# A change to a kernel

A Trainium2 kernel in raw Bass. Each change is traced through the code before it is run; then its result is given, and at the end why.

## The inputs

From the reference program:

~~~python
kernel_name = 'mk_xattn_ffn_d2_seqx_r8_58e187'
~~~

The reference program's inputs, by name, type and shape:

~~~text
x: float32 [32, 64, 256]
ctx_1024: float32 [32, 64, 128]
L0_xattn_Wq: float32 [256, 256]
L0_xattn_bq: float32 [256]
L0_xattn_Wk: float32 [128, 256]
L0_xattn_bk: float32 [256]
L0_xattn_Wv: float32 [128, 256]
L0_xattn_bv: float32 [256]
L0_xattn_Wkv_dca: float32 [128, 512]
L0_xattn_bkv_dca: float32 [512]
L0_xattn_qn_w: float32 [16]
L0_xattn_qn_b: float32 [16]
L0_xattn_kn_w: float32 [16]
L0_xattn_kn_b: float32 [16]
L0_xattn_kn_dca_w: float32 [16]
L0_xattn_kn_dca_b: float32 [16]
L0_xattn_Wo: float32 [256, 256]
L0_xattn_bo: float32 [256]
L0_ffn_gate_w: float32 [256, 768]
L0_ffn_up_w: float32 [256, 768]
L0_ffn_down_w: float32 [768, 256]
L0_ffn_gate_scale: float32 [768]
L0_ffn_up_scale: float32 [768]
L0_ffn_down_scale: float32 [256]
L1_xattn_Wq: float32 [256, 2048]
L1_xattn_Wk: float32 [128, 2048]
L1_xattn_Wv: float32 [128, 2048]
L1_xattn_Wo: float32 [2048, 256]
L1_xattn_gq: float32 [128]
L1_xattn_gk: float32 [128]
L1_ffn_w_gating: float32 [2, 256, 1024]
L1_ffn_w_linear: float32 [1024, 256]
~~~

## The kernel

This version passes the check below. Parts that the changes do not touch are left out, as marked.

~~~python
from contextlib import ExitStack
import numpy as np
import concourse.bass as bass
from concourse import mybir
F32 = mybir.dt.float32
F32R = mybir.dt.float32r
BF16 = mybir.dt.bfloat16
U32 = mybir.dt.uint32
U16 = mybir.dt.uint16
ALU = mybir.AluOpType
ACT = mybir.ActivationFunctionType
AX = mybir.AxisListType
P = 128
B, S, D, CD = 32, 64, 256, 128
ROWS = B * S
NT = ROWS // P
KD = D // P
PER = P // S
H = 16
LN_EPS = 1e-5
# ... lines 21 to 29 left out
J0 = I0 // P
GT = 4
GR = GT * P
NG = NT // GT
DH = 128
RMS_EPS = 1e-5
SCALE1 = DH ** -0.5
HC = 4
NC = H // HC
I1 = 1024
J1 = I1 // P
W0_COLS = KD * 2 * I0 + J0 * D
W1_COLS = KD * H * DH + H * DH
# ... lines 43 to 48 stand in the diff
RSQRT_MAGIC = float(0x5F3759DF)
def after(eng, sem, count):
    if isinstance(count, int) and count <= 0:
        return
    eng.wait_ge(sem, count)
def run_steps(eng, first, loop_first, loop_last, last, unroll, step):
    for i in range(first, loop_first):
        step(i, i % unroll)
    with eng.Fori(loop_first, loop_last - unroll + 1, unroll) as reg:
        for k in range(unroll):
            step(reg + k, (loop_first + k) % unroll)
    for i in range(loop_last, last):
        step(i, i % unroll)
def run_units(eng, step, tile):
# ... lines 63 to 85 left out
def live(i, n):
    return not isinstance(i, int) or 0 <= i < n
def build(nc, A, out):
    x_dram = A["x"].rearrange("b s d -> (b s) d").rearrange("(t p) d -> p t d", p=P)
    out_dram = out.rearrange("b s d -> (b s) d").rearrange("(t p) d -> p t d", p=P)
    ctx_rows = A["ctx_1024"].rearrange("b s d -> (b s) d")
    ctx_dram = ctx_rows.rearrange("(t p) d -> t p d", p=P)
    dup_dram = ctx_rows.rearrange("(t two s) d -> t s two d", two=PER, s=S)
    root = ExitStack()
    with root:
        def sb(stack, name, shape, dt=F32):
            return stack.enter_context(nc.sbuf_tensor(name, shape, dt))
        def sem(name):
            return root.enter_context(nc.semaphore(name))
        bank = [root.enter_context(nc.psum_tensor(f"bank{k}", [P, 512], F32)) for k in range(8)]
        x_sb = sb(root, "x_sb", [P, NT, D])
        ident = sb(root, "ident", [P, P])
        ones_col = sb(root, "ones_col", [P, 1])
        three_half = sb(root, "three_half", [P, 1])
# ... lines 105 to 112 stand in the diff
        down_sc = sb(root, "down_sc", [P, D])
        gq_gk = sb(root, "gq_gk", [P, 2])
        w2 = sb(root, "w2", [P, W2_COLS], BF16)
        w2_gu = w2[:, 0:KD * 2 * I1].rearrange("p (k s n) -> p k s n", k=KD, s=2)
        w2_down = w2[:, KD * 2 * I1:W2_COLS].rearrange("p (j n) -> p j n", j=J1)
# ... lines 118 to 121 left out
        w1_hi = sb(root, "w1_hi", [P, W1_COLS], F32R)
        w1_lo = sb(root, "w1_lo", [P, W1_COLS], F32R)
        w1_q = [w[:, 0:KD * H * DH].rearrange("p (k n) -> p k n", k=KD) for w in (w1_hi, w1_lo)]
        w1_k = [w[:, KD * H * DH:W1_COLS] for w in (w1_hi, w1_lo)]
# ... lines 126 to 131 left out
        c_xhat = sb(root, "c_xhat", [P, 2, D])
# ... lines 133 to 164 left out
        oT = sb(sa, "oT", [P, KD, P])
        sa.close()
        xT_hi = sb(root, "xT_hi", [P, KD, ROWS], F32R)
        xT_lo = sb(root, "xT_lo", [P, KD, ROWS], F32R)
        sf = ExitStack()
# ... lines 170 to 175 stand in the diff
        hid_lo = sb(sf, "hid_lo", [P, 2, GR], F32R)
        y_tmp = sb(sf, "y_tmp", [P, 2, D])
        sf.close()
# ... lines 179 to 186 stand in the diff
        c_ctx = sb(sc, "c_ctx", [P, 2, CD])
        c_dup = sb(sc, "c_dup", [P, 2, PER, CD])
        c_dup_hi = sb(sc, "c_dup_hi", [P, 2, PER, CD], F32R)
        c_dup_lo = sb(sc, "c_dup_lo", [P, 2, PER, CD], F32R)
        c_cT_hi = sb(sc, "c_cT_hi", [P, 2, P], F32R)
# ... lines 192 to 195 left out
        k_sq = sb(sc, "k_sq", [P, HC, DH])
        k_sc = sb(sc, "k_sc", [P, 2, HC, DH])
# ... lines 198 to 226 left out
        x_in, w_in, bias_in = sem("x_in"), sem("w_in"), sem("bias_in")
# ... lines 228 to 230 left out
        rs = sem("row_rstd_steps")
# ... lines 232 to 244 left out
        o_done, o_evac, y_done = sem("o_done"), sem("o_evac"), sem("y_done")
        x_biased, x_updated = sem("x_biased"), sem("x_updated")
        stored = sem("stored")
        cent_ready, sum_ready, max_ready, shifted = sem("cent_ready"), sem("sum_ready"), sem("max_ready"), sem("shifted")
        row_steps = sem("row_steps")
# ... lines 250 to 260 stand in the diff
        c_ctx_in = [sem("c_ctx_in0"), sem("c_ctx_in1")]
        c_dup_in = [sem("c_dup_in0"), sem("c_dup_in1")]
        g_ready, sums_set = sem("g_ready"), sem("sums_set")
        c_xhat_ready, cxT_done, cxT_hi, cxT_lo = sem("c_xhat_ready"), sem("cxT_done"), sem("cxT_hi"), sem("cxT_lo")
# ... lines 265 to 282 left out
        d_rounded_y, d_updated = sem("d_rounded_y"), sem("d_updated")
        k_bank = (bank[1], bank[7])
        block = root.enter_context(nc.Block())
        A_FIRST, A_LOOP0, A_LOOP1, A_LAST = -1, 5, NT - 1, NT + 3
# ... lines 287 to 299 stand in the diff
                eng.wait_ge(done, base + n + 1)
                eng.tensor_tensor(tmp, tmp, half, ALU.mult).then_inc(done, 1)
                eng.wait_ge(done, base + n + 2)
                eng.tensor_tensor(tmp, three_half[:, :].to_broadcast(tmp.shape), tmp, ALU.subtract).then_inc(done, 1)
                eng.wait_ge(done, base + n + 3)
                eng.tensor_tensor(y, y, tmp, ALU.mult).then_inc(done, 1)
        def first_guess(eng, done, base, half, var_sum, scale, eps, y):
            eng.tensor_scalar(half, var_sum, scale * 0.5, eps * 0.5, ALU.mult, ALU.add).then_inc(done, 1)
            eng.tensor_scalar(y, var_sum, scale, eps, ALU.mult, ALU.add).then_inc(done, 1)
            eng.wait_ge(done, base + 2)
# ... lines 310 to 315 stand in the diff
            else:
                bits, exponent = U16, 0x7F80
# ... lines 318 to 334 stand in the diff
            sp.dma_start(wraw[:, 0:D], A["L0_xattn_Wk"]).then_inc(w_in, 16)
            sp.dma_start(wraw[:, D:2 * D], A["L0_xattn_Wv"]).then_inc(w_in, 16)
            sp.dma_start(wraw[:, 2 * D:4 * D], A["L0_xattn_Wkv_dca"]).then_inc(w_in, 16)
            sp.dma_start(wraw[:, 4 * D:6 * D].rearrange("p (k n) -> p k n", k=KD),
                         A["L0_xattn_Wq"].rearrange("(k p) n -> p k n", p=P)).then_inc(w_in, 16)
            sp.dma_start(wo0[:, :, :], A["L0_xattn_Wo"].rearrange("(k p) n -> p k n", p=P)).then_inc(w_in, 16)
            n = 0
            def bias(dst, src):
                nonlocal n
                sp.dma_start(dst, src).then_inc(bias_in, 16)
                n += 1
            bias(bo_bc[:, :], A["L0_xattn_bo"].partition_broadcast(P))
            bias(bqk[:, 0, :], A["L0_xattn_bq"].partition_broadcast(P))
            bias(ln_w[:, 0, :], A["L0_xattn_qn_w"].partition_broadcast(P))
# ... lines 349 to 363 left out
            for s, name in enumerate(("L0_ffn_gate_w", "L0_ffn_up_w")):
                sp.dma_start(w0_raw[:, 0:KD * 2 * I0].rearrange("p (k s n) -> p k s n", k=KD, s=2)[:, :, s, :],
                             A[name].rearrange("(k p) n -> p k n", p=P)).then_inc(w0_in, 16)
            sp.dma_start(w0_raw[:, KD * 2 * I0:W0_COLS].rearrange("p (j n) -> p j n", j=J0),
                         A["L0_ffn_down_w"].rearrange("(j p) n -> p j n", p=P)).then_inc(w0_in, 16)
            sp.dma_start(gate_sc[:, :], A["L0_ffn_gate_scale"].rearrange("(j p) -> p j", p=P),
                         allow_slow_non_contiguous=True).then_inc(sc_in, 16)
            sp.dma_start(up_sc[:, :], A["L0_ffn_up_scale"].rearrange("(j p) -> p j", p=P),
                         allow_slow_non_contiguous=True).then_inc(sc_in, 16)
            sp.dma_start(down_sc[:, :], A["L0_ffn_down_scale"].partition_broadcast(P)).then_inc(sc_in, 16)
            def step(i, k):
                t = i + 1
                if live(t, NT):
                    after(sp, xT_done, t - 1)
# ... lines 378 to 394 stand in the diff
            def load(t, par):
                sp.dma_start(c_ctx[:, par, :], ctx_dram[t]).then_inc(c_ctx_in[par], 16)
                for copy in range(2):
                    sp.dma_start(c_dup[copy * S:(copy + 1) * S, par, :, :], dup_dram[t]).then_inc(c_dup_in[par], 16)
            load(0, 0)
            load(1, 1)
            for t in range(2, NT):
                sp.wait_ge(cT_done, t - 1)
                sp.wait_ge(dup_ready, t - 1)
                load(t, t % 2)
            for g in range(NG):
                rows = slice(GT * g, GT * (g + 1))
                sp.wait_ge(d_updated, GT * (g + 1))
                sp.dma_start(out_dram[:, rows, :], x_sb[:, rows, :]).then_inc(stored, 16)
            sp.wait_ge(stored, NG * 16)
        @block.gpsimd
        def _(pool):
            pool.memset(ident[:, :], 0.0).then_inc(consts, 1)
# ... lines 413 to 415 left out
            pool.affine_select(out=ident[:, :], in_=ident[:, :], compare_op=ALU.not_equal, fill=1.0,
                               base=0, pattern=[[-1, P]], channel_multiplier=1).then_inc(consts, 1)
# ... lines 418 to 423 left out
            pool.wait_ge(x_in, 16)
            def step(i, k):
# ... lines 426 to 433 left out
                if live(t, NT):
# ... lines 435 to 437 left out
                    base = NEWT_N * t
# ... lines 439 to 453 left out
                if live(c, W0_CHUNKS):
                    pool.wait_ge(magic_steps, 2 * c + 2)
                    cols = bass.ds(c * W_CHUNK, W_CHUNK)
# ... lines 457 to 461 left out
            def step(g, j, par):
                u = J0 * g + j
                cols = bass.ds(u * W_CHUNK, W_CHUNK)
# ... lines 465 to 485 left out
            def tile(t, tp):
                pool.wait_ge(dup_hi, t + 1)
                pool.tensor_tensor(c_dup_lo[:, tp, :, :], c_dup[:, tp, :, :], c_dup_hi[:, tp, :, :].bitcast(F32), ALU.subtract).then_inc(dup_ready, 1)
            run_units(pool, step, tile)
            def rounded(t, k):
                pool.wait_ge(d_magic, 2 * (t + 1))
                pool.tensor_tensor(d_xhat[:, k, :], d_xhat[:, k, :], d_rnd[:, k, :], ALU.add).then_inc(d_rounded, 1)
                pool.wait_ge(d_rounded, t + 1)
                pool.tensor_tensor(d_xhat[:, k, :], d_xhat[:, k, :], d_rnd[:, k, :], ALU.subtract).then_inc(d_xhat_ready, 1)
            for t in range(GT):
                rounded(t, t % 2)
            def hidden8(u, par):
                pool.wait_ge(hid_added, u + 1)
                after(pool, d_down_done, u - 1)
                pool.tensor_tensor(hid8[:, par, :], hid_r[:, par, :], h_rnd[:, par, :], ALU.subtract).then_inc(hid8_ready, 1)
# ... lines 501 to 506 left out
            run_groups(pool, J1, 0, step)
            hidden8(NG * J1 - 1, 1)
        @block.vector
        def _(dve):
            dve.wait_ge(w_hi_ready, 3)
            main = wraw[:, 0:2 * D].rearrange("p (h two d) -> p two h d", two=2, d=HD0)
            dve.tensor_tensor(wkv_lo[:, :, 0, :].rearrange("p s (h d) -> p s h d", d=HD0), main,
                              wkv_hi[:, :, 0, :].bitcast(F32).rearrange("p s (h d) -> p s h d", d=HD0), ALU.subtract).then_inc(w_lo_ready, 1)
            dve.tensor_tensor(wkv_lo[:, :, 1, :], wraw[:, 2 * D:4 * D].rearrange("p (s n) -> p s n", s=2),
                              wkv_hi[:, :, 1, :].bitcast(F32), ALU.subtract).then_inc(w_lo_ready, 1)
            dve.tensor_tensor(wq_lo[:, :, :], wraw[:, 4 * D:6 * D].rearrange("p (k n) -> p k n", k=KD),
                              wq_hi[:, :, :].bitcast(F32), ALU.subtract).then_inc(w_lo_ready, 1)
            dve.wait_ge(consts, 4)
# ... lines 520 to 526 stand in the diff
                par = k % 2
                nxt = (k + 1) % 2
                t = i + 1
                if live(t, NT):
                    after(dve, xT_done, t - 1)
                    dve.tensor_scalar(a_xhat[:, nxt, :], x_sb[:, t, :], row_stats[:, t, 0:1], row_rstd[:, t, :],
                                      ALU.subtract, ALU.mult).then_inc(xhat_ready, 1)
                t = i
                if live(t, NT):
                    base = LN_N * t
# ... lines 537 to 539 left out
                    dve.tensor_tensor(flat, bank[1][:, :], bqk[:, :, :].rearrange("p s n -> p (s n)"), ALU.add).then_inc(ln_steps, 1)
                    dve.wait_ge(ln_steps, base + 1)
                    dve.tensor_reduce(qk_mean[:, :], qk_cent[:, :, :], AX.X, ALU.add).then_inc(ln_steps, 1)
                    dve.wait_ge(ln_steps, base + 2)
                    dve.tensor_scalar(qk_mean[:, :], qk_mean[:, :], 1.0 / HD0, None, ALU.mult).then_inc(ln_steps, 1)
                    dve.wait_ge(ln_steps, base + 3)
                    dve.tensor_tensor(qk_cent[:, :, :], qk_cent[:, :, :],
                                      qk_mean[:, :].unsqueeze(2).to_broadcast([P, 2 * H, HD0]), ALU.subtract).then_inc(cent_ready, 1)
                t = i - 2
                if live(t, NT):
                    dve.wait_ge(exp_ready, 2 * t + 2)
                    dve.tensor_reduce(ssum[:, 0, :], prob[:, par, :, 0:MAIN], AX.X, ALU.add).then_inc(sum_ready, 1)
                    dve.tensor_reduce(ssum[:, 1, :], prob[:, par, :, MAIN:S], AX.X, ALU.add).then_inc(sum_ready, 1)
# ... lines 553 to 556 left out
                if live(t, NT):
                    base = LN_N * t + 3
# ... lines 559 to 563 left out
                if live(t, NT):
                    dve.wait_ge(s_group, GRP * (t + 1))
                    for c in range(2):
                        half = bank[5 + c][:, :].rearrange("p (h s) -> p h s", s=S)
# ... lines 568 to 577 left out
                if live(t, NT):
                    dve.wait_ge(max_ready, 4 * (t + 1))
                    after(dve, pt_done, t - 1)
                    for c in range(2):
                        half = bank[5 + c][:, :].rearrange("p (h s) -> p h s", s=S)
                        hh = slice(c * H // 2, (c + 1) * H // 2)
                        for seg, (lo, hi) in enumerate(((0, MAIN), (MAIN, S))):
                            dve.tensor_tensor(prob[:, nxt, hh, lo:hi], half[:, :, lo:hi],
                                              smax[:, seg, hh].unsqueeze(2).to_broadcast([P, H // 2, hi - lo]),
                                              ALU.subtract).then_inc(shifted, 1)
                t = i - 3
                if live(t, NT):
                    dve.wait_ge(y_done, t + 1)
                    dve.wait_ge(x_biased, t + 1)
                    dve.tensor_tensor(x_sb[:, t, :], bank[1][:, 0:D], x_sb[:, t, :], ALU.add).then_inc(x_updated, 1)
                    dve.wait_ge(x_updated, t + 1)
                    dve.bn_stats(row_bn[:, t, :], x_sb[:, t, :]).then_inc(row_steps, 1)
                t = i + 1
                if live(t, NT):
                    dve.wait_ge(xT_hi_ready, 3 * (t + 1))
                    after(dve, v_done, t - 1)
                    dve.tensor_tensor(a_xT_lo[:, nxt, :, :], bank[0][:, 0:D].rearrange("p (k n) -> p k n", k=KD),
                                      a_xT_hi[:, nxt, :, :].bitcast(F32), ALU.subtract).then_inc(xT_lo_ready, 1)
                    for seg, (lo, hi) in enumerate(((0, MAIN), (MAIN, S))):
                        for cp in range(2):
                            keys = bank[0][:, D:D + P].rearrange("p (b s) -> p b s", b=PER)[:, :, lo:hi]
                            dve.tensor_tensor(a_cT_lo[:, nxt, seg, :, cp, lo:hi], keys,
                                              a_cT_hi[:, nxt, seg, :, cp, lo:hi].bitcast(F32), ALU.subtract).then_inc(xT_lo_ready, 1)
                t = i
                if live(t, NT):
                    dve.wait_ge(v_done, t + 1)
                    after(dve, o_done, t - 1)
                    for b in range(PER):
                        for odd in range(2):
                            half = slice(odd * S, (odd + 1) * S)
                            place = v_blk[half, par, b, :, :].rearrange("p j (r w) -> p j r w", w=VSTEP)[:, :, :, odd * HD0:(odd + 1) * HD0]
                            src = bank[2][half, b * D:(b + 1) * D].rearrange("p (j r two d) -> p two j r d", j=2, two=2, d=HD0)[:, odd]
                            bsrc = bv[half, :].rearrange("p (j r two d) -> p two j r d", j=2, two=2, d=HD0)[:, odd]
                            dve.tensor_tensor(place, src, bsrc, ALU.add).then_inc(v_ready, 1)
                c = i + 1
# ... lines 618 to 628 stand in the diff
                                  ALU.subtract, ALU.mult).then_inc(f_xhat_ready, 1)
            def transposed_lo(t, k):
                dve.wait_ge(fT_hi, t + 1)
# ... lines 632 to 663 stand in the diff
                dve.tensor_tensor(w2[:, cols], w2_raw[:, cols], rnd[:, par, :], ALU.subtract).then_inc(w2_ready, 1)
            def group_output(g):
                for b in range(2):
                    if b == 0:
                        dve.wait_ge(down_done, J0 * (g + 1))
                    after(dve, f_updated, GT * g + 2 * b)
                    two = bank[4 + b][:, :].rearrange("p (r n) -> p r n", r=2)
                    rows = x_sb[:, bass.ds(GT * g + 2 * b, 2), :]
                    dve.tensor_tensor(y_tmp[:, :, :], two, down_sc[:, :].unsqueeze(1).to_broadcast([P, 2, D]), ALU.mult).then_inc(f_scaled, 1)
                    dve.wait_ge(f_scaled, 2 * g + b + 1)
                    dve.tensor_tensor(rows, y_tmp[:, :, :], rows, ALU.add).then_inc(f_updated, 2)
                    dve.wait_ge(f_updated, GT * g + 2 * b + 2)
                    for r in range(2):
                        dve.bn_stats(row_bn[:, GT * g + 2 * b + r, :], x_sb[:, GT * g + 2 * b + r, :]).then_inc(row_steps, 1)
# ... lines 678 to 683 stand in the diff
                                  m_hi[:, 2 * n:2 * n + 2, :].bitcast(F32).rearrange("p h n -> p (h n)"), ALU.subtract).then_inc(m_lo_ready, 1)
            dve.wait_ge(m_lo_ready, H // 2)
            dve.memset(sums[:, :, :], 1.0).then_inc(sums_set, 1)
# ... lines 687 to 708 stand in the diff
            ctx_lo(0, 0)
            def step(t, i, k, c):
                par = k % 2
                u = i - 1
                if live(u, NU):
                    dve.wait_ge(newton1, NEWT_N * (u + 1))
                    after(dve, kT_done, u - 1)
                    dve.tensor_tensor(k_sc[:, 1 - par, :, :], k_bank[1 - par][:, :].rearrange("p (h n) -> p h n", n=DH),
                                      rstd1[:, 1 - par, 0:HC].unsqueeze(2).to_broadcast([P, HC, DH]), ALU.mult).then_inc(k_scaled, 1)
                if live(i, NU):
                    dve.wait_ge(k_sq_ready, i + 1)
                    dve.tensor_reduce(sums[:, par, 0:HC], k_sq[:, :, :], AX.X, ALU.add).then_inc(k_sum_ready, 1)
# ... lines 721 to 730 left out
                if live(u, NU):
                    dve.wait_ge(p_exp, u + 1)
                    dve.tensor_reduce(psums[:, :], pr[:, par, :, :], AX.X, ALU.add).then_inc(psum_ready, 1)
                u = i - 4
                if live(u, NU):
                    dve.wait_ge(z_hi_ready, u + 1)
                    dve.tensor_tensor(z_lo[:, :, :].rearrange("p h n -> p (h n)"), bank[5][:, :],
                                      z_hi[:, :, :].bitcast(F32).rearrange("p h n -> p (h n)"), ALU.subtract).then_inc(z_lo_ready, 1)
# ... lines 739 to 743 left out
                if live(u, NU):
                    dve.wait_ge(pT_hi_ready, u + 1)
                    dve.tensor_tensor(pT_lo[:, :, :], bank[4][:, 0:HC // 2 * P].rearrange("p (c n) -> p c n", n=P),
                                      pT_hi[:, :, :].bitcast(F32), ALU.subtract).then_inc(pT_lo_ready, 1)
# ... lines 748 to 752 left out
                if live(u, NU):
# ... lines 754 to 756 left out
                    after(dve, pT_done, u - 1)
                    dve.tensor_tensor(pr[:, 1 - par, :, :], s4, pmax[:, :].unsqueeze(2).to_broadcast([P, HC, S]), ALU.subtract).then_inc(p_shifted, 1)
            def output(t):
                dve.wait_ge(out_done, NC * (t + 1))
                dve.tensor_tensor(x_sb[:, t, :], bank[6][:, 0:D], x_sb[:, t, :], ALU.add).then_inc(c_updated, 1)
# ... lines 762 to 769 stand in the diff
                                  ALU.subtract, ALU.mult).then_inc(d_normed, 1)
                dve.wait_ge(d_normed, t + 1)
# ... lines 772 to 777 stand in the diff
                    transposed8(GT * (g + 1) + j, j % 2)
                if live(u - 1, NG * J1):
                    hidden8(u - 1, 1 - par)
                if j == 2 and live(g - 1, NG):
                    group_output8(g - 1)
            def hidden8(u, par):
                dve.wait_ge(gelu_ready, u + 1)
                dve.tensor_tensor(hid_b[:, par, :], gelu_b[:, par, :], up_b[:, par, :], ALU.mult).then_inc(hid_b_ready, 1)
# ... lines 786 to 789 left out
                dve.tensor_tensor(hid_r[:, par, :], hid_b[:, par, :], h_rnd[:, par, :], ALU.add).then_inc(hid_added, 1)
            def group_output8(g):
                for b in range(2):
                    if b == 0:
                        dve.wait_ge(d_down_done, J1 * (g + 1))
# ... lines 795 to 799 left out
                    dve.tensor_tensor(rows, y_b[:, :, :], rows, ALU.add).then_inc(d_updated, 2)
# ... lines 801 to 804 left out
        def _(act):
            act.wait_ge(w_in, 5 * 16)
            main = wraw[:, 0:2 * D].rearrange("p (h two d) -> p two h d", two=2, d=HD0)
            act.activation(wkv_hi[:, :, 0, :].rearrange("p s (h d) -> p s h d", d=HD0), main, ACT.Copy).then_inc(w_hi_ready, 1)
# ... lines 809 to 811 left out
            def step(i, k):
# ... lines 813 to 819 left out
                if live(t, NT):
                    act.wait_ge(t_done, t + 1)
                    after(act, s_group, GRP * t)
                    for s in range(2):
                        act.activation(qkT[:, s, :, :].rearrange("p c n -> p (c n)"), bank[3 + s][:, :], ACT.Copy).then_inc(t_evac, 1)
                t = i - 2
                if live(t, NT):
                    act.wait_ge(pt_done, t + 1)
                    after(act, o_done, t)
                    for s in range(2):
                        act.activation(probT[:, 4 * s:4 * s + 4, :].rearrange("p c n -> p (c n)"), bank[3 + s][:, :], ACT.Copy).then_inc(pt_evac, 1)
# ... lines 831 to 836 left out
                if live(t, NT):
                    act.wait_ge(xT_done, t + 1)
                    after(act, v_done, t - 1)
                    act.activation(a_xT_hi[:, nxt, :, :], bank[0][:, 0:D].rearrange("p (k n) -> p k n", k=KD), ACT.Copy).then_inc(xT_hi_ready, 1)
                    keys = bank[0][:, D:D + P].rearrange("p (b s) -> p b s", b=PER)
                    for seg, (lo, hi) in enumerate(((0, MAIN), (MAIN, S))):
                        act.activation(a_cT_hi[:, nxt, seg, :, :, lo:hi],
                                       keys[:, :, lo:hi].unsqueeze(2).to_broadcast([P, PER, 2, hi - lo]), ACT.Copy).then_inc(xT_hi_ready, 1)
                t = i - 2
                if live(t, NT):
                    act.wait_ge(o_done, t + 1)
                    after(act, y_done, t)
                    act.activation(oT[:, :, :].rearrange("p k n -> p (k n)"), bank[7][:, 0:D], ACT.Copy).then_inc(o_evac, 1)
            run_steps(act, A_FIRST, A_LOOP0, A_LOOP1, A_LAST, 2, step)
# ... lines 851 to 859 stand in the diff
                act.activation(hid_hi[:, par, :], hid[:, par, :], ACT.Copy).then_inc(hid_hi_ready, 1)
            def step(g, j, par):
                u = J0 * g + j
                act.wait_ge(gate_done, u + 1)
                after(act, hid_ready, u - 1)
                act.activation(silu[:, par, :], bank[par][:, :], ACT.Silu, scale=gate_sc[:, j:j + 1]).then_inc(silu_ready, 1)
                if live(u - 1, NG * J0):
                    hidden_hi(u - 1, 1 - par)
# ... lines 868 to 873 stand in the diff
            hidden_hi(NG * J0 - 1, 1)
            for n in range(H // 2):
                if n % 2 == 0:
                    act.wait_ge(wvT_done, n // 2 + 1)
                    after(act, m_done, n)
# ... lines 879 to 888 stand in the diff
                act.activation(c_cT_hi[:, tp, :], bank[4][:, D:D + P], ACT.Copy).then_inc(cT_hi, 1)
            ctx_hi(0, 0)
            act.wait_ge(g_ready, 1)
            def step(t, i, k, c):
# ... lines 893 to 900 left out
                if live(u, NU):
                    act.wait_ge(kT_done, u + 1)
                    after(act, s_done, u - 1)
                    act.activation(kT[:, 1 - par, :, :].rearrange("p h n -> p (h n)"), bank[2][:, :], ACT.Copy, scale=gk_q[:, :]).then_inc(kT_ready, 1)
# ... lines 905 to 909 left out
                if live(u, NU):
                    act.wait_ge(z_done, u + 1)
                    after(act, out_done, u)
                    act.activation(z_hi[:, :, :].rearrange("p h n -> p (h n)"), bank[5][:, :], ACT.Copy).then_inc(z_hi_ready, 1)
                if live(i, NU):
# ... lines 915 to 918 left out
                    act.activation(qT[:, par, :, :].rearrange("p h n -> p (h n)"), bank[0][:, :], ACT.Copy).then_inc(qT_ready, 1)
# ... lines 920 to 960 left out
        def _(pe):
# ... lines 962 to 964 left out
            def step(i, k):
# ... lines 966 to 1031 left out
                if live(t, NT):
# ... lines 1033 to 1037 left out
                    nc.tensor.transpose(bank[0][:, D:D + P], a_ctx[:, nxt, :], ident[:, :]).then_inc(xT_done, 1)
# ... lines 1039 to 1050 left out
            run_steps(pe, A_FIRST, A_LOOP0, A_LOOP1, A_LAST, 2, step)
            pe.wait_ge(w0_steps, 2 * W0_CHUNKS)
            def transposed(t, k):
                pe.wait_ge(f_xhat_ready, t + 1)
                after(pe, fT_lo, t - 1)
# ... lines 1056 to 1061 stand in the diff
                u = J0 * g + j
                pe.wait_ge(hid_lo_ready, u + 1)
                if j == 0:
                    after(pe, f_updated, GT * g)
                for r in range(GT):
                    for n, part in enumerate((hid_hi, hid_lo)):
                        last = nc.tensor.matmul(bank[4 + r // 2][:, (r % 2) * D:(r % 2 + 1) * D],
                                                part[:, par, r * P:(r + 1) * P], w0_down[:, j, :],
                                                start=j == 0 and n == 0 and r % 2 == 0,
                                                stop=j == J0 - 1 and n == 1, skip_group_check=True)
                last.then_inc(down_done, 1)
            def step(g, j, par):
                u = J0 * g + j
                rows = bass.ds(g * GR, GR)
                if j == 0:
                    pe.wait_ge(fT_lo, GT * (g + 1))
                for s, (done, free) in enumerate(((gate_done, silu_ready), (up_done, hid_ready))):
                    after(pe, free, u - 1)
                    for kk in range(KD):
                        w = w0_gu[:, kk, s, j * P:(j + 1) * P]
                        nc.tensor.matmul(bank[2 * s + par][:, :], w, xT_hi[:, kk, rows], start=kk == 0, stop=False)
                        last = nc.tensor.matmul(bank[2 * s + par][:, :], w, xT_lo[:, kk, rows], start=False, stop=kk == KD - 1)
                    last.then_inc(done, 1)
# ... lines 1085 to 1090 stand in the diff
                    down(g - 1, J0 + j - 2, par)
# ... lines 1092 to 1099 stand in the diff
                    for hh in range(HC):
                        last = nc.tensor.transpose(bank[0][:, hh * P:(hh + 1) * P], wv_raw[:, 2 * n + hh, :], ident[:, :])
                    last.then_inc(wvT_done, 1)
                    pe.wait_ge(wvT_ready, n // 2 + 1)
                after(pe, m_lo_ready, n - 1)
                for e in range(2):
                    h = 2 * n + e
# ... lines 1107 to 1119 stand in the diff
                nc.tensor.transpose(bank[4][:, D:D + P], c_ctx[:, tp, :], ident[:, :]).then_inc(cT_done, 1)
            ctx_T(0, 0)
            def step(t, i, k, c):
                par, tp = k % 2, k // NC
                if live(i, NU):
# ... lines 1125 to 1127 left out
                    cols = slice(c * HC * DH, (c + 1) * HC * DH)
                    three(k_bank[par][:, :], (c_cT_hi[:, tp, :], c_cT_lo[:, tp, :]), (w1_k[0][:, cols], w1_k[1][:, cols]), True, True).then_inc(k_done, 1)
# ... lines 1130 to 1133 left out
                if live(u, NU):
# ... lines 1135 to 1138 left out
                    for odd in range(2):
# ... lines 1140 to 1147 left out
                        last.then_inc(z_done if odd else z_even, 1)
# ... lines 1149 to 1260 left out
~~~

## The check

Each version is built for the chip and then run in the instruction-level simulator with its race detector on. The run must end, and the outputs must be finite and agree with the reference within bounds. A version can fail by a data race, a semaphore race, a deadlock, NaN or inf, wrong values, a read of memory that it has not written, or a refusal by the build. The simulator fills memory that was never written with NaN and refuses most reads of bytes that still belong to an earlier tile. The race detector takes semaphore waits and drains, with what follows from them, as order. Queue order serves between TensorE's matmuls and transposes, except in the row-tile case below; on another engine it does not order a compute instruction's write after an earlier compute instruction's read, whatever the distance. It also counts as data races, when nothing orders them, two engines on one PSUM bank and 32-partition quadrant, reads included; two matmuls from different row tiles of one tiling mode into one bank and quadrant; and two Pool instructions in which different Q7 cores both read or both write the same 16 partitions, the cores being counted from each operand's start partition. A wait on an engine's compute instruction covers its earlier compute instructions. Most reads of SBUF or PSUM bytes last written under another tensor's name are refused, padding included.

## Change 1, to the kernel above

~~~diff
--- before.py
+++ after.py
@@ -43,6 +43,8 @@
 W2_COLS = KD * 2 * I1 + J1 * D
 W_CHUNK = 256
 W0_CHUNKS = W0_COLS // W_CHUNK
+W_PIECE = 1024
+W_PIECES = W1_COLS // W_PIECE
 NU = NT * NC
 E4M3_LEAST = 2.0 ** -6
 VSTEP = P + PAD
@@ -105,8 +107,8 @@
         row_stats = sb(root, "row_stats", [P, NT, 2])
         row_bn = sb(root, "row_bn", [P, NT, 6])
         row_rstd = sb(root, "row_rstd", [P, NT, 1])
-        row_u = sb(root, "row_u", [P, NT])
-        row_v = sb(root, "row_v", [P, NT])
+        row_u = sb(root, "row_u", [P, GT])
+        row_v = sb(root, "row_v", [P, GT])
         rnd = sb(root, "rnd", [P, 2, W_CHUNK])
         gate_sc = sb(root, "gate_sc", [P, J0])
         up_sc = sb(root, "up_sc", [P, J0])
@@ -170,6 +172,7 @@
         w2_raw = sb(sf, "w2_raw", [P, W2_COLS])
         w1_raw = sb(sf, "w1_raw", [P, W1_COLS])
         f_xhat = sb(sf, "f_xhat", [P, 2, D])
+        f_next = sb(sf, "f_next", [P, 2, D])
         silu = sb(sf, "silu", [P, 2, GR])
         hid = sb(sf, "hid", [P, 2, GR])
         hid_hi = sb(sf, "hid_hi", [P, 2, GR], F32R)
@@ -179,8 +182,8 @@
         sm = ExitStack()
         m_hi = sb(sm, "m_hi", [P, H, D], F32R)
         sv = ExitStack()
-        wv_raw = sb(sv, "wv_raw", [P, H, DH])
-        wo_raw = sb(sv, "wo_raw", [P, H, D])
+        wv_raw = w1_raw[:, 0:H * DH].rearrange("p (h n) -> p h n", h=H)
+        wo_raw = w1_raw[:, H * DH:H * (DH + D)].rearrange("p (h n) -> p h n", h=H)
         wvT = sb(sv, "wvT", [P, HC, CD])
         sv.close()
         sc = ExitStack()
@@ -250,11 +253,12 @@
         s_group = sem("s_group")
         w0_in, sc_in = sem("w0_in"), sem("sc_in")
         magic_steps, w0_steps = sem("magic_steps"), sem("w0_steps")
-        w1_in, w1_hi_ready, w1_lo_ready = sem("w1_in"), sem("w1_hi_ready"), sem("w1_lo_ready")
+        w1_hi_ready, w1_lo_ready = sem("w1_hi_ready"), sem("w1_lo_ready")
         f_xhat_ready, fT_done, fT_hi, fT_lo = sem("f_xhat_ready"), sem("fT_done"), sem("fT_hi"), sem("fT_lo")
         gate_done, up_done, down_done = sem("gate_done"), sem("up_done"), sem("down_done")
         silu_ready, hid_ready, hid_hi_ready, hid_lo_ready = sem("silu_ready"), sem("hid_ready"), sem("hid_hi_ready"), sem("hid_lo_ready")
         f_scaled, f_updated = sem("f_scaled"), sem("f_updated")
+        piece_in = [sem(f"piece_in{n}") for n in range(W_PIECES)]
         w2_magic, w2_added, w2_ready = sem("w2_magic"), sem("w2_added"), sem("w2_ready")
         wvo_in, g_in = sem("wvo_in"), sem("g_in")
         wvT_done, wvT_ready, m_done, m_hi_ready, m_lo_ready = sem("wvT_done"), sem("wvT_ready"), sem("m_done"), sem("m_hi_ready"), sem("m_lo_ready")
@@ -287,13 +291,13 @@
         GUESS_N, NEWT_N, AFF_N = 4, 12, 4
         LN_N = 4 + GUESS_N
         BIAS_DMAS = 4 + PER * (4 + 2 + 4)
-        RS_N = NT + GUESS_N + NEWT_N
+        RS_N = 6 + GUESS_N + NEWT_N
         def clip_u(n):
             return min(n, NU) if isinstance(n, int) else n
         def clip(n):
             return min(n, NT) if isinstance(n, int) else n
-        def newton_steps(eng, done, base, y, half, tmp):
-            for n in range(0, NEWT_N, 4):
+        def newton_steps(eng, done, base, y, half, tmp, first=0, last=NEWT_N):
+            for n in range(first, last, 4):
                 if n:
                     eng.wait_ge(done, base + n)
                 eng.tensor_tensor(tmp, y, y, ALU.mult).then_inc(done, 1)
@@ -310,6 +314,14 @@
             eng.tensor_scalar(y.bitcast(U32), y.bitcast(U32), 1, None, ALU.logical_shift_right).then_inc(done, 1)
             eng.wait_ge(done, base + 3)
             eng.tensor_scalar(y.bitcast(U32), y.bitcast(U32), -1.0, RSQRT_MAGIC, ALU.mult, ALU.add).then_inc(done, 1)
+        def weights_in(eng, g, j):
+            u, chunks = J0 * g + j, W_PIECE // W_CHUNK
+            if isinstance(g, int):
+                if u % chunks == 0:
+                    eng.wait_ge(piece_in[u // chunks], 2 * 16)
+            elif j == 0:
+                for s in piece_in[J0 // chunks + 1:]:
+                    eng.wait_ge(s, 2 * 16)
         def e4m3_magic(eng, done, base, w, magic, power=None):
             if power is None:
                 power, bits, exponent = magic, U32, 0x7F800000
@@ -318,17 +330,32 @@
             eng.tensor_scalar(power.bitcast(bits), w.bitcast(bits), exponent, None, ALU.bitwise_and).then_inc(done, 1)
             eng.wait_ge(done, base + 1)
             eng.tensor_scalar(magic, power, E4M3_LEAST, 1.5 * 2.0 ** 20, ALU.max, ALU.mult).then_inc(done, 1)
-        def row_rstd_all(dve, phase):
-            base = phase * RS_N
-            dve.wait_ge(row_steps, NT * (phase + 1))
-            for t in range(NT):
-                dve.bn_aggr(row_stats[:, t, :], row_bn[:, t, :]).then_inc(rs, 1)
-            base += NT
-            dve.wait_ge(rs, base)
-            first_guess(dve, rs, base, row_u[:, :], row_stats[:, :, 1], 1.0, LN_EPS, row_rstd[:, :, 0])
-            dve.wait_ge(rs, base + GUESS_N)
-            newton_steps(dve, rs, base + GUESS_N, row_rstd[:, :, 0], row_u[:, :], row_v[:, :])
-            dve.wait_ge(rs, base + GUESS_N + NEWT_N)
+        def row_guess(dve, phase, g):
+            tiles = bass.ds(GT * g, GT)
+            even, odd = row_bn[:, tiles, 1:3], row_bn[:, tiles, 4:6]
+            base = RS_N * (NG * phase + g)
+            dve.wait_ge(row_steps, NT * phase + GT * (g + 1))
+            after(dve, rs, base)
+            u, v, mean, var = row_u[:, :], row_v[:, :], row_stats[:, tiles, 0], row_stats[:, tiles, 1]
+            dve.tensor_tensor(u, even[:, :, 0], odd[:, :, 0], ALU.add).then_inc(rs, 1)
+            dve.tensor_tensor(v, even[:, :, 0], odd[:, :, 0], ALU.subtract).then_inc(rs, 1)
+            dve.tensor_tensor(var, even[:, :, 1], odd[:, :, 1], ALU.add).then_inc(rs, 1)
+            dve.wait_ge(rs, base + 3)
+            dve.tensor_scalar(mean, u, 0.5, None, ALU.mult).then_inc(rs, 1)
+            dve.tensor_tensor(v, v, v, ALU.mult).then_inc(rs, 1)
+            dve.wait_ge(rs, base + 5)
+            dve.scalar_tensor_tensor(var, v, D / 4, var, ALU.mult, ALU.add).then_inc(rs, 1)
+            dve.wait_ge(rs, base + 6)
+            first_guess(dve, rs, base + 6, u, var, 1.0 / D, LN_EPS, row_rstd[:, tiles, 0])
+        def row_newton(dve, phase, g, first=0, last=NEWT_N):
+            base = RS_N * (NG * phase + g) + 6 + GUESS_N
+            dve.wait_ge(rs, base + first)
+            newton_steps(dve, rs, base, row_rstd[:, bass.ds(GT * g, GT), 0], row_u[:, :], row_v[:, :], first, last)
+            dve.wait_ge(rs, base + last)
+        def row_rstd_of(dve, phase, groups):
+            for g in groups:
+                row_guess(dve, phase, g)
+                row_newton(dve, phase, g)
         @block.sync
         def _(sp):
             sp.dma_start(x_sb[:, :, :], x_dram).then_inc(x_in, 16)
@@ -378,17 +405,24 @@
                     sp.dma_start(a_ctx[:, (k + 1) % 2, :], ctx_dram[t]).then_inc(ctx_in[(k + 1) % 2], 16)
             run_steps(sp, A_FIRST, A_LOOP0, A_LOOP1, A_LAST, 2, step)
             sp.wait_ge(x_updated, NT)
-            sp.dma_start(w1_raw[:, 0:KD * H * DH].rearrange("p (k n) -> p k n", k=KD),
-                         A["L1_xattn_Wq"].rearrange("(k p) n -> p k n", p=P)).then_inc(w1_in, 16)
-            sp.dma_start(w1_raw[:, KD * H * DH:W1_COLS], A["L1_xattn_Wk"]).then_inc(w1_in, 16)
-            for s in range(2):
-                sp.dma_start(w2_raw[:, 0:KD * 2 * I1].rearrange("p (k s n) -> p k s n", k=KD, s=2)[:, :, s, :],
-                             A["L1_ffn_w_gating"][s].rearrange("(k p) n -> p k n", p=P)).then_inc(w1_in, 16)
-            sp.dma_start(w2_raw[:, KD * 2 * I1:W2_COLS].rearrange("p (j n) -> p j n", j=J1),
-                         A["L1_ffn_w_linear"].rearrange("(j p) n -> p j n", p=P)).then_inc(w1_in, 16)
-            sp.wait_ge(f_updated, NT)
-            sp.dma_start(wv_raw[:, :, :], A["L1_xattn_Wv"].rearrange("p (h n) -> p h n", h=H)).then_inc(wvo_in, 16)
-            sp.dma_start(wo_raw[:, :, :], A["L1_xattn_Wo"].rearrange("(h p) n -> p h n", p=P)).then_inc(wvo_in, 16)
+            wide = [A["L1_xattn_Wq"][k * P:(k + 1) * P, :] for k in range(KD)] + [A["L1_xattn_Wk"]]
+            gu = [A["L1_ffn_w_gating"][s][k * P:(k + 1) * P, :] for k in range(KD) for s in range(2)]
+            down = A["L1_ffn_w_linear"].rearrange("(j p) n -> p j n", p=P)
+            for piece in range(W_PIECES):
+                cols = slice(piece * W_PIECE, (piece + 1) * W_PIECE)
+                half = slice(piece % 2 * W_PIECE, (piece % 2 + 1) * W_PIECE)
+                sp.dma_start(w1_raw[:, cols], wide[piece // 2][:, half]).then_inc(piece_in[piece], 16)
+                if piece < 2 * KD:
+                    sp.dma_start(w2_raw[:, cols], gu[piece]).then_inc(piece_in[piece], 16)
+                else:
+                    js = slice((piece - 2 * KD) * J1 // 2, (piece - 2 * KD + 1) * J1 // 2)
+                    sp.dma_start(w2_raw[:, cols].rearrange("p (j n) -> p j n", n=D), down[:, js, :]).then_inc(piece_in[piece], 16)
+            sp.wait_ge(w1_lo_ready, H * DH // W_CHUNK)
+            sp.dma_start(wv_raw, A["L1_xattn_Wv"].rearrange("p (h n) -> p h n", h=H)).then_inc(wvo_in, 16)
+            for half in range(2):
+                hs = slice(half * H // 2, (half + 1) * H // 2)
+                sp.wait_ge(w1_lo_ready, (H * DH + (half + 1) * H // 2 * D) // W_CHUNK)
+                sp.dma_start(wo_raw[:, hs, :], A["L1_xattn_Wo"].rearrange("(h p) n -> p h n", p=P)[:, hs, :]).then_inc(wvo_in, 16)
             for n, name in enumerate(("gq", "gk")):
                 sp.dma_start(gq_gk[:, n:n + 1], A["L1_xattn_" + name].rearrange("(p n) -> p n", n=1)).then_inc(g_in, 16)
             sp.wait_ge(m_lo_ready, H // 2)
@@ -520,7 +554,7 @@
             dve.wait_ge(x_in, 16)
             for t in range(NT):
                 dve.bn_stats(row_bn[:, t, :], x_sb[:, t, :]).then_inc(row_steps, 1)
-            row_rstd_all(dve, 0)
+            row_rstd_of(dve, 0, range(NG))
             dve.wait_ge(zeros, 4)
             dve.wait_ge(bias_in, BIAS_DMAS * 16)
             def step(i, k):
@@ -618,11 +652,11 @@
                 if live(c, W0_CHUNKS):
                     after(dve, w0_steps, 2 * (c - 1))
                     e4m3_magic(dve, magic_steps, 2 * c, w0_raw[:, bass.ds(c * W_CHUNK, W_CHUNK)], rnd[:, nxt, :])
+                if isinstance(i, int) and i == NT + 1:
+                    row_rstd_of(dve, 1, range(NG - 1))
             dve.wait_ge(w0_in, 3 * 16)
             run_steps(dve, A_FIRST, A_LOOP0, A_LOOP1, A_LAST, 2, step)
-            row_rstd_all(dve, 1)
             dve.wait_ge(sc_in, 3 * 16)
-            dve.wait_ge(w1_in, 5 * 16)
             def transposed(t, k):
                 after(dve, fT_done, t - 1)
                 dve.tensor_scalar(f_xhat[:, k, :], x_sb[:, t, :], row_stats[:, t, 0:1], row_rstd[:, t, :],
@@ -632,32 +666,50 @@
                 cols = bass.ds(t * P, P)
                 dve.tensor_tensor(xT_lo[:, :, cols], bank[6 + k][:, 0:D].rearrange("p (k n) -> p k n", k=KD),
                                   xT_hi[:, :, cols].bitcast(F32), ALU.subtract).then_inc(fT_lo, 1)
+            def xhat(t, k, to):
+                dve.tensor_scalar(to[:, k, :], x_sb[:, t, :], row_stats[:, t, 0:1], row_rstd[:, t, :],
+                                  ALU.subtract, ALU.mult).then_inc(c_xhat_ready, 1)
+            def xhat_lo(t, k):
+                dve.wait_ge(cxT_hi, t + 1)
+                cols = bass.ds(t * P, P)
+                dve.tensor_tensor(xT_lo[:, :, cols], bank[6 + k][:, 0:D].rearrange("p (k n) -> p k n", k=KD),
+                                  xT_hi[:, :, cols].bitcast(F32), ALU.subtract).then_inc(cxT_lo, 1)
             for t in range(GT):
                 transposed(t, t % 2)
                 transposed_lo(t, t % 2)
+            row_rstd_of(dve, 1, range(NG - 1, NG))
             def step(g, j, par):
                 u = J0 * g + j
                 t = GT * (g + 1) + j
                 more = j < GT and live(t, NT)
                 if more:
                     transposed(t, j % 2)
-                if j < J0:
-                    dve.wait_ge(up_done, u + 1)
-                    dve.wait_ge(silu_ready, u + 1)
-                    after(dve, hid_lo_ready, u - 1)
-                    dve.scalar_tensor_tensor(hid[:, par, :], bank[2 + par][:, :], up_sc[:, j:j + 1], silu[:, par, :],
-                                             ALU.mult, ALU.mult).then_inc(hid_ready, 1)
+                dve.wait_ge(up_done, u + 1)
+                dve.wait_ge(silu_ready, u + 1)
+                after(dve, hid_lo_ready, u - 1)
+                dve.scalar_tensor_tensor(hid[:, par, :], bank[2 + par][:, :], up_sc[:, j:j + 1], silu[:, par, :],
+                                         ALU.mult, ALU.mult).then_inc(hid_ready, 1)
                 if more:
                     transposed_lo(t, j % 2)
+                early = j >= 2 and live(g - 1, NG)
+                if j == 2 and early:
+                    row_newton(dve, 2, g - 1, 4)
+                if early:
+                    xhat(GT * (g - 1) + j - 2, j % 2, f_next)
                 cols = bass.ds(u * W_CHUNK, W_CHUNK)
+                weights_in(dve, g, j)
                 dve.wait_ge(w1_hi_ready, u + 1)
                 dve.tensor_tensor(w1_lo[:, cols], w1_raw[:, cols], w1_hi[:, cols].bitcast(F32), ALU.subtract).then_inc(w1_lo_ready, 1)
                 after(dve, w2_ready, u - 1)
                 e4m3_magic(dve, w2_magic, 2 * u, w2_raw[:, cols], rnd[:, par, :])
                 if live(u - 1, NG * J0):
                     round_w2(u - 1, 1 - par)
+                if early:
+                    xhat_lo(GT * (g - 1) + j - 2, 1 - j % 2)
                 if j == 1 and live(g - 1, NG):
                     group_output(g - 1)
+                    row_guess(dve, 2, g - 1)
+                    row_newton(dve, 2, g - 1, 0, 4)
             def round_w2(u, par):
                 cols = bass.ds(u * W_CHUNK, W_CHUNK)
                 dve.wait_ge(w2_added, u + 1)
@@ -678,6 +730,7 @@
             run_groups(dve, J0, 0, step)
             round_w2(NG * J0 - 1, 1)
             group_output(NG - 1)
+            row_rstd_of(dve, 2, range(NG - 1, NG))
             for n in range(H // 2):
                 dve.wait_ge(m_hi_ready, n + 1)
                 dve.tensor_tensor(m_lo[:, 2 * n:2 * n + 2, :].rearrange("p h n -> p (h n)"), bank[1 + n % 2][:, :],
@@ -687,22 +740,11 @@
             dve.wait_ge(sums_set, 1)
             dve.wait_ge(g_in, 2 * 16)
             dve.tensor_tensor(gk_q[:, :], gq_gk[:, 0:1], gq_gk[:, 1:2], ALU.mult).then_inc(g_ready, 1)
-            row_rstd_all(dve, 2)
-            def xhat(t, k):
-                after(dve, cxT_done, t - 1)
-                dve.tensor_scalar(c_xhat[:, k, :], x_sb[:, t, :], row_stats[:, t, 0:1], row_rstd[:, t, :],
-                                  ALU.subtract, ALU.mult).then_inc(c_xhat_ready, 1)
-            def xhat_lo(t, k):
-                dve.wait_ge(cxT_hi, t + 1)
-                cols = bass.ds(t * P, P)
-                dve.tensor_tensor(xT_lo[:, :, cols], bank[6 + k][:, 0:D].rearrange("p (k n) -> p k n", k=KD),
-                                  xT_hi[:, :, cols].bitcast(F32), ALU.subtract).then_inc(cxT_lo, 1)
-            def all_xhat(t, k):
-                if live(t, NT):
-                    xhat(t, k)
-                if live(t - 1, NT):
-                    xhat_lo(t - 1, 1 - k)
-            run_steps(dve, 0, 2, NT, NT + 1, 2, all_xhat)
+            for t in range(NT - GT, NT + 1):
+                if t < NT:
+                    xhat(t, t % 2, c_xhat)
+                if t > NT - GT:
+                    xhat_lo(t - 1, (t - 1) % 2)
             def ctx_lo(t, tp):
                 dve.wait_ge(cT_hi, t + 1)
                 dve.tensor_tensor(c_cT_lo[:, tp, :], bank[4][:, D:D + P], c_cT_hi[:, tp, :].bitcast(F32), ALU.subtract).then_inc(cT_lo, 1)
@@ -762,8 +804,8 @@
                 dve.wait_ge(c_updated, t + 1)
                 dve.bn_stats(row_bn[:, t, :], x_sb[:, t, :]).then_inc(row_steps, 1)
             run_units(dve, step, lambda t, tp: None)
+            row_rstd_of(dve, 3, range(NG - 1))
             output(NT - 1)
-            row_rstd_all(dve, 3)
             def transposed8(t, k):
                 after(dve, dT_done, t - 1)
                 dve.tensor_scalar(d_xhat[:, k, :], x_sb[:, t, :], row_stats[:, t, 0:1], row_rstd[:, t, :],
@@ -772,6 +814,7 @@
                 e4m3_magic(dve, d_magic, 2 * t, d_xhat[:, k, :], d_rnd[:, k, :])
             for t in range(GT):
                 transposed8(t, t % 2)
+            row_rstd_of(dve, 3, range(NG - 1, NG))
             def step(g, j, par):
                 u = J1 * g + j
                 if j < GT and live(g + 1, NG):
@@ -851,9 +894,11 @@
             def transposed_hi(t, k):
                 act.wait_ge(fT_done, t + 1)
                 act.activation(xT_hi[:, :, bass.ds(t * P, P)], bank[6 + k][:, 0:D].rearrange("p (k n) -> p k n", k=KD), ACT.Copy).then_inc(fT_hi, 1)
+            def xhat_hi(t, k):
+                act.wait_ge(cxT_done, t + 1)
+                act.activation(xT_hi[:, :, bass.ds(t * P, P)], bank[6 + k][:, 0:D].rearrange("p (k n) -> p k n", k=KD), ACT.Copy).then_inc(cxT_hi, 1)
             for t in range(GT):
                 transposed_hi(t, t % 2)
-            act.wait_ge(w1_in, 5 * 16)
             def hidden_hi(u, par):
                 act.wait_ge(hid_ready, u + 1)
                 after(act, down_done, u - 1)
@@ -868,6 +913,9 @@
                 t = GT * (g + 1) + j
                 if j < GT and live(t, NT):
                     transposed_hi(t, j % 2)
+                if j >= 2 and live(g - 1, NG):
+                    xhat_hi(GT * (g - 1) + j - 2, 1 - j % 2)
+                weights_in(act, g, j)
                 cols = bass.ds(u * W_CHUNK, W_CHUNK)
                 act.activation(w1_hi[:, cols], w1_raw[:, cols], ACT.Copy).then_inc(w1_hi_ready, 1)
             run_groups(act, J0, 0, step)
@@ -879,10 +927,8 @@
                     act.activation(wvT[:, :, :].rearrange("p h n -> p (h n)"), bank[0][:, :], ACT.Copy).then_inc(wvT_ready, 1)
                 act.wait_ge(m_done, n + 1)
                 act.activation(m_hi[:, 2 * n:2 * n + 2, :].rearrange("p h n -> p (h n)"), bank[1 + n % 2][:, :], ACT.Copy).then_inc(m_hi_ready, 1)
-            def all_xhat(t, k):
-                act.wait_ge(cxT_done, t + 1)
-                act.activation(xT_hi[:, :, bass.ds(t * P, P)], bank[6 + k][:, 0:D].rearrange("p (k n) -> p k n", k=KD), ACT.Copy).then_inc(cxT_hi, 1)
-            run_steps(act, 0, 2, NT, NT, 2, all_xhat)
+            for t in range(NT - GT, NT):
+                xhat_hi(t, t % 2)
             def ctx_hi(t, tp):
                 act.wait_ge(cT_done, t + 1)
                 after(act, k_done, NC * (t - 1))
@@ -1056,6 +1102,11 @@
                 for kk in range(KD):
                     last = nc.tensor.transpose(bank[6 + k][:, kk * P:(kk + 1) * P], f_xhat[:, k, kk * P:(kk + 1) * P], ident[:, :])
                 last.then_inc(fT_done, 1)
+            def xhat_T(t, k, par, source):
+                pe.wait_ge(c_xhat_ready, t + 1)
+                for kk in range(KD):
+                    last = nc.tensor.transpose(bank[6 + k][:, kk * P:(kk + 1) * P], source[:, par, kk * P:(kk + 1) * P], ident[:, :])
+                last.then_inc(cxT_done, 1)
             for t in range(GT):
                 transposed(t, t % 2)
             def down(g, j, par):
@@ -1085,6 +1136,8 @@
                 t = GT * (g + 1) + j
                 if j < GT and live(t, NT):
                     transposed(t, j % 2)
+                if j >= 2 and live(g - 1, NG):
+                    xhat_T(GT * (g - 1) + j - 2, 1 - j % 2, j % 2, f_next)
                 if j >= 2:
                     down(g, j - 2, par)
                 elif live(g - 1, NG):
@@ -1092,8 +1145,8 @@
             run_groups(pe, J0, 0, step)
             down(NG - 1, J0 - 2, 0)
             down(NG - 1, J0 - 1, 1)
-            pe.wait_ge(x_in, 16)
-            pe.wait_ge(wvo_in, 2 * 16)
+            pe.wait_ge(w2_ready, NG * J0)
+            pe.wait_ge(wvo_in, 3 * 16)
             for n in range(H // 2):
                 if n % 2 == 0:
                     after(pe, wvT_ready, n // 2)
@@ -1107,13 +1160,9 @@
                     last = nc.tensor.matmul(bank[1 + n % 2][:, e * D:(e + 1) * D], wvT[:, h % HC, :], wo_raw[:, h, :], start=True, stop=True)
                 last.then_inc(m_done, 1)
             pe.wait_ge(m_lo_ready, H // 2)
-            def all_xhat(t, k):
-                pe.wait_ge(c_xhat_ready, t + 1)
+            for t in range(NT - GT, NT):
                 after(pe, cxT_lo, t - 1)
-                for kk in range(KD):
-                    last = nc.tensor.transpose(bank[6 + k][:, kk * P:(kk + 1) * P], c_xhat[:, k, kk * P:(kk + 1) * P], ident[:, :])
-                last.then_inc(cxT_done, 1)
-            run_steps(pe, 0, 2, NT, NT, 2, all_xhat)
+                xhat_T(t, t % 2, t % 2, c_xhat)
             pe.wait_ge(cxT_lo, NT)
             def ctx_T(t, tp):
                 pe.wait_ge(c_ctx_in[tp], 8 * (t - tp) + 16)
~~~

### Trace

1. Hunks in order.
- Constants: W_PIECE=1024, W_PIECES=W1_COLS/1024. row_u/row_v shrink to [P,GT]; f_next [P,2,D] is added in sf.
- wv_raw and wo_raw become views of w1_raw. w1_in goes; piece_in[n] arrive.
- RS_N becomes 6+4+12=22. newton_steps takes first/last. weights_in, row_guess, row_newton and row_rstd_of are added.
- SP loads weights in pieces and gates wv/wo on w1_lo_ready.
- DVE: row statistics go by groups of four tiles; L1's xhat for tiles 0..11 moves into the FFN steps (banks 6 and 7, f_next); tiles 12..15 stay in a tail.
- ACT and PE mirror it with xhat_hi and xhat_T. PE's waits before the M phase change to `w2_ready` and `wvo_in, 3*16`.

2. Sizes. NT=16, NG=4. W1_COLS=2·16·128+2048=6144, so there are 6 pieces and 24 chunks. W2_COLS=4096+2048=6144. One chunk per FFN unit gives NG·J0=24, J0=6. The views: wv is columns 0:2048, wo is 2048:16·384=6144. Both fit exactly.

3. Piece contents. Wq rows k, half columns, land at k·2048+half·1024, the old (k n) layout. The list `gu` runs k outside and s inside, which is (k s n) with n=1024. Pieces 4 and 5 take j 0:4 and 4:8, 1024 columns each. Layouts agree.

4. Does every chunk wait for its piece? Static g=0: u=0 waits piece 0 and u=4 piece 1, each at 32 from its own two DMAs. With a register g, j==0 waits pieces 2..5 (`piece_in[6//4+1:]`); u=6,7 lie in piece 1, already awaited. Static g=3 awaits piece 5 at u=20. run_groups is left out, but g=0 must be static, since `live(g-1, NG)` is true for a register. ACT and DVE both call weights_in before reading; round_w2 waits for w2_added, and the earlier magic step has waited for the piece. Pool's w2_raw lines are left out.

5. Can the wv/wo DMA overwrite live w1_raw? wv waits w1_lo_ready 8 = columns 0:2048 consumed. wo half 0 waits (2048+2048)/256=16, half 1 waits 24. DVE's subtraction itself waited on w1_hi_ready, so ACT's read is covered too. Three DMAs give 48, PE's count. The bytes stay under the name w1_raw.

6. What stood behind the removed `sp.wait_ge(f_updated, NT)`? It also protected the overlays and banks of the M phase. sm starts where sf started: m_hi takes 16384 bytes, wvT the next 2048, all inside w2_raw's 24576. Readers of w2_raw end with round_w2(23), and `pe.wait_ge(w2_ready, NG * J0)` precedes the first M transpose; ACT writes wvT and m_hi only after wvT_done and m_done. Banks 0..2: last readers are silu and hid of units 22 and 23. DVE waited silu_ready 24 and ran hid before round_w2(23), so w2_ready 24 covers both. Banks 4 and 5, read by group_output(3), are not used in M. sc buffers shown loaded by SP wait on m_lo_ready 8, hence after PE's last wo_raw read. m_lo's placement is in left-out lines.

7. row_guess counts: 3+2+1=6, first_guess 4, Newton 12: 22. Calls run in order: phase 0 groups 0..3, phase 1 groups 0..2 then 3, and so on, so base=22·(4·phase+g) is always the running total. The split Newton (0..4 at j=1, 4..12 at j=2) waits base+4 in between. `after(dve, rs, base)` orders new writes of row_u and row_v after the last Newton reads.

8. The arithmetic, taking elements 1,2 and 4,5 of bn_stats as mean and sum of squared deviations for each half: mean=(a+b)/2, M2 sum + (a−b)²·128·128/256 = ·64 = D/4, then scale 1/D. It is right under that layout; the Trainium skill does not say the layout.

9. Row_steps thresholds. Phase 1 at i=17: t=14 has just been done, 16+15=31 ≥ 28. Group 3 needs 32, given at i=18, before the call after the loop. Phase 2 at g: 32+4g, produced by group_output(g−1) just before. Phase 3 groups 0..2 need 60 from tiles 0..11; only tile 15's output is kept out of run_units. Reachable.

10. Same-engine overwrites on DVE, where queue order does not serve. Phase 2 rewrites row_stats of tiles read by transposed(); transposed_lo waited fT_hi, which follows fT_done, which follows that read. Phase 3 rewrites what xhat read; cxT_hi covers it. row_bn rewrites follow rs waits.

11. Banks 6 and 7 in FFN steps. At j, the f transpose uses 6+j%2 and xhat uses 6+(1−j%2). Trip g=1: j=2 f in 6, xhat T=0 in 7; j=3 f in 7, xhat T=1 in 6; j=4 T=2 in 7; j=5 T=3 in 6; then g=2, j=0 f in 6. Is 6 free there? fT_lo says nothing of xhat, yet PE waits f_xhat_ready for that tile, and DVE issues that after xhat_lo(3); a wait on a DVE instruction covers earlier ones, and xhat_lo waited cxT_hi. At j=3, f in 7 after T=0: again f_xhat_ready follows xhat_lo(0). At j=2, xhat in 7 after f of j=1: c_xhat_ready follows transposed_lo. At j=4, T=2 in 7 follows transposed_lo of j=3. All close through DVE's stream.

12. f_next slot j%2: rewritten at j=4, read by PE at j=2. DVE's xhat_lo in step 2 waited cxT_hi, after cxT_done. For c_xhat, xhat(14) comes after xhat_lo(12), so the dropped cxT_done wait is replaced.

13. xT_hi/xT_lo of group g−1 are overwritten during group g. PE's gate and up matmuls on those rows precede xhat_T in its queue, and cxT_done covers them; TensorE matmuls complete in program order. xT_lo follows through cxT_hi.

14. Deadlock? Step u: DVE runs xhat before its w1_hi wait; PE runs xhat_T before down(g, j−2); ACT waits cxT_done before w1_hi; DVE waits cxT_hi last. No cycle. At j=2 down(g,0) needs f_updated 4g, given in j=1. The tail runs M in PE, ACT and DVE, then tiles 12..15; t=12 in bank 6 follows T=11 by c_xhat_ready 13, issued after xhat_lo(11).

15. Space: f_next adds 2048 bytes, the sv stack shrinks; the total cannot be formed. Five more semaphores net; the full count is not printed.

16. Weighing: no fault was found. The riskiest new access is PE's reuse of banks 6 and 7 between f and xhat tiles; f_xhat_ready and c_xhat_ready, raised by DVE after each xhat_lo or transposed_lo, close it. The M phase is closed by `pe.wait_ge(w2_ready, NG * J0)`. The forecast is a pass, with residual doubt in the left-out placements.

Verdict before the run: it passes the check (chance of passing: 82 in 100).

### Result

The version passed the check.

## Why change 1 passed

A near version failed with a semaphore race:

~~~text
SemaphoreRace: Activation (I-5704) waits for semaphore $146 w1_in >= 16, which can be met by SP (I-122) (incremented it to 16) and also by SP (I-132) (incremented it to 96): on hardware the wait may pass after either.
~~~

From that version to this one (the hunks that bear on the fault; one other is left out):

~~~diff
--- before.py
+++ after.py
@@ -254,9 +254,10 @@
         w0_in, sc_in = sem("w0_in"), sem("sc_in")
         magic_steps, w0_steps = sem("magic_steps"), sem("w0_steps")
-        w1_in, w2_in, w1_hi_ready, w1_lo_ready = sem("w1_in"), sem("w2_in"), sem("w1_hi_ready"), sem("w1_lo_ready")
+        w1_hi_ready, w1_lo_ready = sem("w1_hi_ready"), sem("w1_lo_ready")
         f_xhat_ready, fT_done, fT_hi, fT_lo = sem("f_xhat_ready"), sem("fT_done"), sem("fT_hi"), sem("fT_lo")
         gate_done, up_done, down_done = sem("gate_done"), sem("up_done"), sem("down_done")
         silu_ready, hid_ready, hid_hi_ready, hid_lo_ready = sem("silu_ready"), sem("hid_ready"), sem("hid_hi_ready"), sem("hid_lo_ready")
         f_scaled, f_updated = sem("f_scaled"), sem("f_updated")
+        piece_in = [sem(f"piece_in{n}") for n in range(W_PIECES)]
         w2_magic, w2_added, w2_ready = sem("w2_magic"), sem("w2_added"), sem("w2_ready")
         wvo_in, g_in = sem("wvo_in"), sem("g_in")
@@ -315,8 +316,11 @@
             eng.tensor_scalar(y.bitcast(U32), y.bitcast(U32), -1.0, RSQRT_MAGIC, ALU.mult, ALU.add).then_inc(done, 1)
         def weights_in(eng, g, j):
-            chunks = W_PIECE // W_CHUNK
-            if isinstance(g, int) and g == 0 and (J0 * g + j) % chunks == 0 or isinstance(g, int) is False and j == 0:
-                for s in (w1_in, w2_in):
-                    eng.wait_ge(s, 16 * (j // chunks + 1) if isinstance(g, int) else 16 * W_PIECES)
+            u, chunks = J0 * g + j, W_PIECE // W_CHUNK
+            if isinstance(g, int):
+                if u % chunks == 0:
+                    eng.wait_ge(piece_in[u // chunks], 2 * 16)
+            elif j == 0:
+                for s in piece_in[J0 // chunks + 1:]:
+                    eng.wait_ge(s, 2 * 16)
         def e4m3_magic(eng, done, base, w, magic, power=None):
             if power is None:
@@ -408,10 +412,10 @@
                 cols = slice(piece * W_PIECE, (piece + 1) * W_PIECE)
                 half = slice(piece % 2 * W_PIECE, (piece % 2 + 1) * W_PIECE)
-                sp.dma_start(w1_raw[:, cols], wide[piece // 2][:, half]).then_inc(w1_in, 16)
+                sp.dma_start(w1_raw[:, cols], wide[piece // 2][:, half]).then_inc(piece_in[piece], 16)
                 if piece < 2 * KD:
-                    sp.dma_start(w2_raw[:, cols], gu[piece]).then_inc(w2_in, 16)
+                    sp.dma_start(w2_raw[:, cols], gu[piece]).then_inc(piece_in[piece], 16)
                 else:
                     js = slice((piece - 2 * KD) * J1 // 2, (piece - 2 * KD + 1) * J1 // 2)
-                    sp.dma_start(w2_raw[:, cols].rearrange("p (j n) -> p j n", n=D), down[:, js, :]).then_inc(w2_in, 16)
+                    sp.dma_start(w2_raw[:, cols].rearrange("p (j n) -> p j n", n=D), down[:, js, :]).then_inc(piece_in[piece], 16)
             sp.wait_ge(w1_lo_ready, H * DH // W_CHUNK)
             sp.dma_start(wv_raw, A["L1_xattn_Wv"].rearrange("p (h n) -> p h n", h=H)).then_inc(wvo_in, 16)
~~~

The easiest place to break is the switch from one wait for all weights to waits for single pieces while later pieces are still in flight.

In the near version all six w1_raw loads raise `w1_in` by 16 each, and ACT waits for 16 before the first chunk. The message names that pair: the wait `w1_in >= 16` can be met by SP (I-122), which brought it to 16, or by SP (I-132), which brought it to 96, the sixth load. The ids step by two, which fits the alternation with the w2_raw loads.

The rule comes from the message, and the Trainium skill's page on DMA gives the reason: up to 16 engines each post their own +1, so with two DMAs in flight on one semaphore an intermediate value does not show which bytes have landed.

`piece_in = [sem(f"piece_in{n}") for n in range(W_PIECES)]` closes it. Each semaphore takes exactly two DMAs, and `eng.wait_ge(piece_in[u // chunks], 2 * 16)` waits for their whole sum, so no other piece can meet it. The register branch awaits pieces 2 to 5 the same way, each at its full 32. `wvo_in` at 48 is likewise the full sum of three.

On a chip. No chip run of this version is shown, and a pass in the simulator leaves that open.

The trace in hindsight. The forecast was right. Step 4 decided it: each piece is "at 32 from its own two DMAs". It established that every chunk waits, but did not say that a partial count on a semaphore shared by loads in flight together would be a race. Step 5 recounted the other full sum, 48. Step 12 explains why dropping `after(dve, cxT_done, t - 1)` from `xhat` is safe, which the pass bears out. Step 8 rested on an assumed layout of bn_stats; the pass settles it for the simulator. Steps 4, 6, 9 and 15 leaned on left-out lines (run_groups, m_lo's placement, run_units, the space and semaphore totals); the pass settles those doubts for the build and the simulator.

To carry over. When one bulk load is split into pieces that are consumed as they arrive, check that each wait asks for the full sum of every DMA in flight on its semaphore; a partial count on a semaphore shared by several pieces in flight together proves nothing about any one of them.
